# A change to a kernel

A Trainium2 kernel in raw Bass. Each change is traced through the code before it is run; then its result is given, and at the end why.

## The inputs

From the reference program:

~~~python
kernel_name = 'mk_xattn_ffn_d1_seqx_r4_076a68'
~~~

The reference program's inputs, by name, type and shape:

~~~text
x: float32 [4, 512, 1024]
ctx_4096: float32 [4, 64, 1024]
L0_xattn_Wq: float32 [1536, 1024]
L0_xattn_Wk: float32 [384, 1024]
L0_xattn_Wv: float32 [384, 1024]
L0_xattn_Wo: float32 [1024, 1536]
L0_ffn_gate_w: float32 [1024, 8]
L0_ffn_up_w: float32 [1024, 2048]
L0_ffn_down_w: float32 [2048, 1024]
L0_ffn_fc1_w: float32 [1024, 512]
L0_ffn_fc2_w: float32 [512, 1024]
L0_ffn_expert_w: float32 [512, 512]
L0_ffn_ln_gamma: float32 [1024]
L0_ffn_ln_beta: float32 [1024]
~~~

## The kernel

This version passes the check below. Parts that the changes do not touch are left out, as marked.

~~~python
import concourse.bass as bass
from concourse import mybir
from collections import namedtuple
from contextlib import ExitStack
def xattn_ffn_kernel(nc, x, xt, ctx, wqkv, wo, gate_w, up_w, down_w, fc1_w, fc2_w, expert_w, gamma, beta, out):
    f32 = mybir.dt.float32
    f32r = mybir.dt.float32r
    ALU = mybir.AluOpType
    ACT = mybir.ActivationFunctionType
    AX = mybir.AxisListType
    P = 128
    B, S, D = x.shape
    C = ctx.shape[2] // B
    T = S + C
    HD = 96
    E = wo.shape[0]
    H = E // HD
    KVE = (wqkv.shape[0] * P - E) // 2
    KV = KVE // HD
    G = H // KV
    F = up_w.shape[0] * P
    L = fc1_w.shape[0] * P
# ... lines 23 to 26 left out
    ST = S // P
    NT = T // P + 1
    QC, KC = E // P, KVE // P
    FC, LC = F // P, L // P
# ... lines 31 to 49 left out
    with es:
        SLOT = 2 * D
# ... lines 52 to 54 left out
        for first, n in PLAIN:
            with ExitStack() as at:
                if first:
                    at.enter_context(nc.sbuf_tensor(f"before_{first}_{n}", [P, first], f32))
                pieces[first, n] = at.enter_context(nc.sbuf_tensor(f"plain_{first}_{n}", [P, n], f32))
        MM = es.enter_context(nc.sbuf_tensor("operands", [P, 22 * SLOT + 1152], f32r))
        SF = es.enter_context(nc.sbuf_tensor("staging", [P, 10 * D], f32))
        ident = es.enter_context(nc.sbuf_tensor("ident", [P, P], f32))
        sm = es.enter_context(nc.sbuf_tensor("small", [P, 344], f32))
# ... lines 64 to 66 left out
        def plain(a, n):
            first, size = min((at for at in PLAIN if at[0] <= a and a + n <= sum(at)), key=lambda at: at[1])
            return pieces[first, size][:, a - first:a - first + n]
# ... lines 70 to 80 left out
        ve, rec, rt, nt1, rstd = (sm[:, 56 + 4 * i:60 + 4 * i] for i in range(5))
# ... lines 82 to 96 left out
        def past(s, v):
            s, base = s if isinstance(s, Later) else (s, 0)
            return s, base + v + credits[s.name][1]
        idle = es.enter_context(nc.semaphore("idle"))
# ... lines 101 to 108 left out
        def norm_z(tag, xn, last_free, first=(6, 7), tiles=False):
# ... lines 110 to 125 left out
            def load(e, src, b):
                e.wait_ge(*past(zl if tiles else zt, b * DK))
                e.sem_inc(idle, 1)
# ... lines 129 to 131 left out
            def dve_norm(e, b, by_tile=None, z=True):
                n = [0]
                def link(ins, last=True):
                    n[0] += 1
                    ins.then_inc(ch, 1)
                    if last:
                        e.wait_ge(*past(ch, b * LN_CHAIN + n[0]))
                        e.sem_inc(idle, 1)
                if not by_tile:
                    e.wait_ge(*past(ld, b * 16 + 16 - ld_first))
                    e.sem_inc(idle, 1)
                for t in range(ST):
                    if by_tile:
                        e.wait_ge(*past(ld_t[t], 16))
                        e.sem_inc(idle, 1)
# ... lines 147 to 152 left out
                if by_tile:
                    e.tensor_scalar(nmean, mv[:, :, 0], -1.0, None, ALU.mult).then_inc(cp, 1)
# ... lines 155 to 159 left out
                e.sem_inc(idle, 1)
                if by_tile:
                    e.tensor_copy(rt, rt_ps).then_inc(cp, 1)
                    e.wait_ge(*past(cp, 2))
                    e.sem_inc(idle, 1)
# ... lines 165 to 176 left out
            def act_center(e, t):
                e.wait_ge(*past(cp, 1))
                e.activation(xn[:, t, :], xn[:, t, :], ACT.Identity, bias=nmean[:, t:t + 1]).then_inc(cx, 1)
            def act_scale(e, t):
                e.wait_ge(*past(ch, LN_CHAIN))
                e.wait_ge(*past(cx, (t + 1) // 2))
                e.activation(xn[:, t, :], xn[:, t, :], ACT.Copy, scale=rstd[:, t:t + 1]).then_inc(zn, 1)
            def act_sqrt(e, b, to=rt):
                e.wait_ge(*past(ch, b * LN_CHAIN + 14))
                e.activation(to, rec, ACT.Sqrt).then_inc(sq, 1)
# ... lines 187 to 193 left out
            def act_hi(e, b, k):
# ... lines 195 to 199 left out
                e.activation(zhi[:, k, :], z_bank(b, k), ACT.Copy).then_inc(zh, 1)
# ... lines 201 to 282 left out
        def raw_high(e, n):
            e.wait_ge(*past(r_ld[ring(n)], 16 * ring_use(n) + 16))
            e.activation(raw_parts(n)[0], raw_half(n), ACT.Copy).then_inc(w_hia, 1)
# ... lines 286 to 302 left out
        def p0_sp(e):
# ... lines 304 to 310 left out
            e.sem_inc(idle, 1)
# ... lines 312 to 352 left out
        def p0_act(e):
            def staged_hi(n):
                e.wait_ge(*past(c_mm, n + 1))
                e.activation(c_stage[n][0], c_bank(n), ACT.Copy).then_inc(c_sh, 1)
# ... lines 357 to 409 left out
        def a_turned_load(e, b):
            e.wait_ge(*past(a_ch, b * LN_CHAIN + 2 * ST))
            e.sem_inc(idle, 1)
            e.dma_start(XT, xt.rearrange("b p k s -> (b p) k s")[bass.ds(b * P, P)]).then_inc(a_xt, 16)
        def a_moments_out(e, b):
            e.wait_ge(*past(a_ch, b * LN_CHAIN + LN_CHAIN))
            e.sem_inc(idle, 1)
            e.wait_ge(*past(a_cp, b + A_CP))
            e.sem_inc(idle, 1)
            for q, src in enumerate((mean, rstd)):
                e.dma_start(m_d[q * S:(q + 1) * S].rearrange("(p t) -> p t", t=ST), src).then_inc(a_ms, 16)
        def a_moments_in(e, b):
# ... lines 422 to 424 left out
            e.sem_inc(idle, 1)
            e.wait_ge(*past(a_ms, b * 32))
            e.sem_inc(idle, 1)
            e.dma_start(MR, m_d.partition_broadcast(P)).then_inc(a_mr, 16)
        def a_pool(e):
            def take_mean(k):
                e.tensor_tensor(XT[:, k, :], XT[:, k, :], MR[:, 0:S], ALU.subtract).then_inc(a_sub, 1)
            with e.Fori(1, B) as b:
# ... lines 433 to 435 left out
                for k in range(DK):
# ... lines 437 to 439 left out
                    e.tensor_tensor(XT[:, k, :], XT[:, k, :], MR[:, S:2 * S], ALU.mult).then_inc(a_mul, 1)
        def a_hi_next(e, b, k):
# ... lines 442 to 446 left out
            e.activation(zhi[:, k, :], XT[:, k, :], ACT.Copy).then_inc(a_zh, 1)
# ... lines 448 to 450 left out
        def a_sp(e):
            more = [[13], [14, 15, 16], [17, 18], [19, 20], [21, 22], [23]]
            for n in range(A_EV):
# ... lines 454 to 461 left out
                for k in [NF + q for q in (more[n] if n < len(more) else [])]:
# ... lines 463 to 465 left out
                    if (c, h) == (10, 0):
                        e.wait_ge(*past(c_st, 16 * C_ST))
                        e.sem_inc(idle, 1)
# ... lines 469 to 523 left out
        def a_hi_out(e, b, n):
# ... lines 525 to 528 left out
            e.activation(stage[r][0][:, 0:w], a_bank(n), ACT.Copy, scale=a_scale(n)).then_inc(a_sh, 1)
        def a_lo_out(e, b, n):
            w = NB if n < NQK else KVE
            e.wait_ge(*past(a_sh, b * A_EV + n + 1))
            e.scalar_tensor_tensor(stage[n % RS][1][:, 0:w], a_bank(n), a_scale(n), raw(stage[n % RS][0][:, 0:w]),
                                   ALU.mult, ALU.subtract).then_inc(a_ev, 1)
# ... lines 535 to 629 left out
        b_os = [sem(f"b_o_stored{r}", 16) for r in range(2 * G)]
# ... lines 631 to 655 left out
        def b_load_vc(e, g, p):
            for i, to in ((0, vp[p][0][0:C]), (0, vp[p][0][C:P]), (1, vp[p][1][0:C])):
                e.dma_start(raw(to[:, ST, 0:HD]), v_d[i][bass.ds(g * T + S, C), :]).then_inc(b_vc[p], 16)
        def b_sp_eng(e):
            def row_in(i, o):
# ... lines 661 to 663 left out
                e.sem_inc(idle, 1)
# ... lines 665 to 667 left out
            def turn(i, o):
                r = o % 2
                e.wait_ge(*past(b_oe, head(i, o) + 1))
                e.sem_inc(idle, 1)
                e.dma_start(s4[r], ou[o][HD:HD + 1, :].rearrange("o (p c) -> o p c", c=ST)).then_inc(b_s4[r], 16)
            def put_recip(i, o):
                r = o % 2
                e.wait_ge(*past(b_rcp, head(i, o) + 1))
                e.sem_inc(idle, 1)
                e.dma_start(sum_row(i, o).rearrange("(p c) -> p c", c=ST), r4[r]).then_inc(b_rs[r], 16)
            def spread(i, o):
                r = o % 2
                e.wait_ge(*past(b_rs[r], 16 * nth(i, o, 2) + 16))
                e.sem_inc(idle, 1)
                e.wait_ge(*past(b_om, head(i, o) - 1))
                e.sem_inc(idle, 1)
                e.dma_start(rb[r], sum_row(i, o).partition_broadcast(HD)).then_inc(b_bc[r], 16)
            def store(i, o):
                e.wait_ge(*past(b_om, head(i, o) + 1))
                e.sem_inc(idle, 1)
                e.dma_start(o_d[bass.ds(head(i, o) * HD, HD), :], ou[o][0:HD, :]).then_inc(b_os[o], 16)
            def body(i, last, first=False):
                for hh in range(2 * G):
# ... lines 691 to 696 left out
                    if a == 2 and not (last and p == 1):
                        e.wait_ge(*past(b_pt, g * (G * NT)))
                        e.sem_inc(idle, 1)
# ... lines 700 to 704 left out
                    if a == 0 and not (first and p == 0) and not (last and p == 1):
                        e.wait_ge(*past(b_st, g * (G * NT)))
                        e.sem_inc(idle, 1)
                        b_load_k(e, g + 1, 1 - p, 1)
                    if a == G - 1 and not last:
                        e.wait_ge(*past(b_st, g * (G * NT) + G * NT))
                        e.sem_inc(idle, 1)
# ... lines 712 to 731 left out
            e.sem_inc(idle, 1)
# ... lines 733 to 758 left out
        def b_pool(e):
# ... lines 760 to 766 left out
            def scale(i, o):
# ... lines 768 to 770 left out
                e.tensor_tensor(ou[o][0:HD, :], ou[o][0:HD, :], rb[r], ALU.mult).then_inc(b_om, 1)
# ... lines 772 to 906 left out
        def b_act(e):
# ... lines 908 to 920 left out
            def hi(i, o, j):
# ... lines 922 to 925 left out
                e.activation(pt[j][0][0:n], pst[j // 2][0:n], ACT.Copy).then_inc(b_hia, 1)
            def lower(i, o):
# ... lines 928 to 930 left out
                e.activation(pst[2][0:C], s_bank[(o * NT + ST) % 4][C:P], ACT.Copy).then_inc(b_lw, 1)
# ... lines 932 to 939 left out
            def out(i, o):
                e.wait_ge(*past(b_pt, head(i, o) * NT + NT))
                e.wait_ge(*past(b_os[o], 16 * nth(i, o, 2 * G)))
                e.activation(ou[o], o_bank(o), ACT.Copy).then_inc(b_oe, 1)
# ... lines 944 to 947 left out
            def wo_high(i, q, h):
                e.wait_ge(*past(wo_ld, (i * 2 + q) * 16 + 16))
                e.activation(wo_part(i, q, h * NB), wo_raw[:, h * NB:(h + 1) * NB], ACT.Copy).then_inc(wo_hi, 1)
# ... lines 951 to 1006 left out
        def b_dve(e):
# ... lines 1008 to 1015 left out
            def add(i, o):
                bank = s_bank[(o * NT + ST) % 4]
                e.wait_ge(*past(b_lw, head(i, o) + 1))
                e.tensor_tensor(bank[0:C], bank[0:C], pst[2][0:C], ALU.add).then_inc(b_ad, 1)
# ... lines 1020 to 1074 left out
        def xb_add(e, n):
# ... lines 1076 to 1078 left out
            beta_row, to = xb_tiles(n)
            e.tensor_tensor(to, XR, beta_row, ALU.add).then_inc(cc_xb, 1)
# ... lines 1081 to 1084 left out
        Z_EARLY = 6
        Z_LINKS = [3 * len(ts) + 6 for ts in Z_JOBS]
        Z_TURNS = [2 * len(ts) for ts in Z_JOBS]
        z_ld, z_ch, z_sq, z_dn, z_tn = (sem(f"z_{n}") for n in ("x1_loaded", "chain", "sqrt", "normalized", "turned"))
        z_tr = [sem(f"z_turned_stored{r}") for r in range(3)]
        def z_rows(j):
# ... lines 1091 to 1097 stand in the diff
            e.wait_ge(*past(cc_st, 16 * (ts[-1] + 1)))
            if j >= 2:
                e.wait_ge(*past(z_tn, sum(Z_TURNS[:j - 1] if j < Z_EARLY else Z_TURNS[:j])))
            e.dma_start(z_rows(j), x1_d[ts[0] * P:(ts[-1] + 1) * P, :].rearrange("(t p) d -> p t d", p=P)).then_inc(z_ld, 16)
        def z_norm(e, j):
            xn, nt = z_rows(j), len(Z_JOBS[j])
            n = [sum(Z_LINKS[:j])]
            def link(ins, last=True):
                n[0] += 1
                ins.then_inc(z_ch, 1)
                if last:
                    e.wait_ge(*past(z_ch, n[0]))
            e.wait_ge(*past(z_ld, 16 * j + 16))
            for t in range(nt):
                for h in range(2):
                    link(e.bn_stats(stats[:, t, h, :], xn[:, t, h * NB:(h + 1) * NB]), (t, h) == (nt - 1, 1))
# ... lines 1114 to 1126 left out
        def z_root(e, j):
            nt = len(Z_JOBS[j])
            e.wait_ge(*past(z_ch, sum(Z_LINKS[:j]) + 3 * nt + 2))
            e.activation(rt[:, 0:nt], rec[:, 0:nt], ACT.Sqrt).then_inc(z_sq, 1)
# ... lines 1131 to 1137 left out
        def z_stored(e, j):
            if j >= Z_EARLY:
                e.wait_ge(*past(z_tr[2], 64 * (j - Z_EARLY + 1)))
            elif j >= 0:
                e.wait_ge(*past(z_tr[j % 2], 128 * (j // 2 + 1)))
        def z_out(e, j):
            e.wait_ge(*past(z_tn, sum(Z_TURNS[:j + 1])))
            for t, n in enumerate(Z_JOBS[j]):
                b, s0 = n // ST, n % ST * P
                to = zt_d[32 * b:32 * b + 32, :].rearrange("j (u s) -> j u s", s=S)
                for a in range(4):
                    e.dma_start(to[:, :, s0 + 32 * a:s0 + 32 * a + 32],
                                z_turned(j)[32 * a:32 * a + 32, t, :].rearrange("j (u i) -> j u i", i=32)).then_inc(z_tr[2 if j >= Z_EARLY else j % 2], 16)
        NQ = 4
        FQ = D // NQ
        FB = 1
        exT = [mmf(Z0 + i * LC * L, LC * L) for i in range(2)]
        f2 = [[mmf(Z0 + 2 * LC * L + (2 * r + i) * LC * FQ, LC * FQ) for i in range(2)] for r in range(2)]
        ex_raw = SF[:, 0:LC * L]
        f2_raw = [SF[:, 2 * D:3 * D], SF[:, 3 * D:4 * D]]
        f_out = SF[:, 4 * D:5 * D]
        f_xld, f_xhi, f_xlo = (sem(f"fold_expert_{n}") for n in ("loaded", "hi", "lo"))
# ... lines 1160 to 1163 left out
        def f_load(e, i):
            if i > 1:
                e.wait_ge(*past(f_lo, i - 1))
            e.dma_start(f2_raw[i % 2], fc2_w[i]).then_inc(f_ld[i % 2], 16)
        def f_store(e, i):
            e.wait_ge(*past(f_ev, i + 1))
            e.dma_start(w_d.rearrange("(t p) n -> p t n", p=P)[:, :, i * FQ:(i + 1) * FQ],
                        f_out.rearrange("p (t n) -> p t n", t=LC)).then_inc(f_st, 16)
# ... lines 1172 to 1186 left out
        def f_expert_hi(e):
            e.wait_ge(*past(f_xld, 16))
            e.activation(exT[0], ex_raw, ACT.Copy).then_inc(f_xhi, 1)
        def f_fc2_hi(e, i):
# ... lines 1191 to 1193 left out
            e.activation(f2[i % 2][0], f2_raw[i % 2], ACT.Copy).then_inc(f_hi, 1)
        def f_evac(e, i):
            e.wait_ge(*past(f_mm, i + 1))
            e.wait_ge(*past(f_st, i * 16))
            e.activation(f_out, f_bank(i), ACT.Copy).then_inc(f_ev, 1)
        def f_expert_lo(e):
            e.wait_ge(*past(f_xhi, 1))
            e.tensor_tensor(exT[1], ex_raw, raw(exT[0]), ALU.subtract).then_inc(f_xlo, 1)
# ... lines 1202 to 1204 left out
        def c_load_unit(e, b, t, u):
            n = b * ST + t
            e.wait_ge(*past(cc_use, n * 4 + u - 3))
            e.sem_inc(idle, 1)
            src = o_d[bass.ds(b * E + u * CU * P, CU * P), t * P:(t + 1) * P]
            e.dma_start(raw(cu[u][1]), src.rearrange("(c p) s -> p c s", p=P)).then_inc(cc_ld[u], 16)
        def c_first_loads(e):
            e.wait_ge(*past(b_st, (NH - G) * NT))
            e.sem_inc(idle, 1)
            for r in range(2 * G):
                e.wait_ge(*past(b_os[r], H // (2 * G) * 16))
            for u in range(4):
                c_load_unit(e, 0, 0, u)
            e.wait_ge(*past(wo_lo, 2 * QC))
            c_load_x(e, 0)
            e.dma_start(xb_tiles(0)[0], beta.partition_broadcast(P)).then_inc(bet_l, 16)
        def c_load_x(e, n):
            e.dma_start(XR, x_r[bass.ds(n * P, P), :]).then_inc(cc_xl, 16)
# ... lines 1223 to 1240 stand in the diff
                    c_load_x(e, n)
                    xb_store(e, n - 1)
# ... lines 1243 to 1255 stand in the diff
            d_next_loads(e)
            e.wait_ge(*past(cc_x1, B * ST))
            e.sem_inc(idle, 1)
            e.dma_start(x1_d[(B * ST - 1) * P:B * ST * P, :], XR).then_inc(cc_st, 16)
            xb_store(e, LAST_C)
        def c_units_hi(e, n, units=range(4)):
            for u in units:
                e.wait_ge(*past(cc_ld[u], n * 16 + 16))
                e.activation(cu[u][0], raw(cu[u][1]), ACT.Copy).then_inc(cc_hi, 1)
        def c_units_lo(e, n, units=range(4)):
            for u in units:
                e.wait_ge(*past(cc_hi, n * 4 + u + 1))
                e.tensor_tensor(cu[u][1], raw(cu[u][1]), raw(cu[u][0]), ALU.subtract).then_inc(cc_lo, 1)
        def c_act(e):
            for n in range(B * ST):
                b, t = n // ST, n % ST
                if n == FB * ST:
# ... lines 1273 to 1281 left out
                if b == FB:
                    f_fc2_hi(e, t)
                    if t:
# ... lines 1285 to 1295 stand in the diff
        def c_bank0(n):
            return 2 * (n % 2)
        def c_step(e, n, t, k):
# ... lines 1299 to 1317 left out
        def c_dve(e):
            def tile(n):
                e.wait_ge(*past(cc_use, n * 4 + 4))
                e.wait_ge(*past(cc_xl, n * 16 + 16))
                e.tensor_tensor(XR, PS[:, c_bank0(n):c_bank0(n) + 2, :].rearrange("p b n -> p (b n)"), XR, ALU.add).then_inc(cc_x1, 1)
                xb_add(e, n)
            for n in range(B * ST - 1):
                b, t = n // ST, n % ST
                if b == FB:
# ... lines 1327 to 1335 left out
                if n == LAST_C - 2:
                    w_sum_op(e, 0, 5)
                    z_sum(e, 0, 5)
            z_sum(e, 0, 6)
# ... lines 1340 to 1349 stand in the diff
            for p in (6, 2):
                z_lo(e, 0, p)
                w_lo_op(e, 0, p)
# ... lines 1353 to 1355 left out
        NF5 = (FC + LC) // 4
        NIT = 2 * NF5
# ... lines 1358 to 1399 left out
        d_os = [later(b_os[i], 16 * heads) for i in range(7)]
        d_gw, d_gm, d_gl, d_gt = (sem(f"d_gate_{n}") for n in ("weights", "product", "staged", "turned"))
        d_gc, d_rst, d_rld = sem("d_gate_chain"), sem("d_gate_stored"), sem("d_gate_spread")
        GW = mmf(45056, DK * 2 * NE).rearrange("p (k e) -> p k e", k=DK)
# ... lines 1404 to 1413 stand in the diff
        def scaled(it):
            return it in GATED
# ... lines 1416 to 1424 left out
        def slot_free(e, n):
            if n < 0:
                if n >= -2:
                    e.wait_ge(*past(cc_x1, B * ST + n + 1))
                else:
                    e.wait_ge(*past(f_ev, NQ))
# ... lines 1431 to 1442 left out
        def wait_slot(e, g, p):
            if g > 0:
                e.wait_ge(*after_product(last_step(g - 1), p))
            elif p in (7, 6, 2, 3, 4):
                unit = {7: 1, 6: 2, 2: 3, 3: 4, 4: 4}[p]
                e.wait_ge(*past(cc_use, LAST_C * 4 + unit))
        def wait_z_slot(e, q, p):
            if q > 0:
                e.wait_ge(*after_product(NF5 * q - 1, p))
            elif p in (7, 2, 3, 4):
                e.wait_ge(*past(cc_use, LAST_C * 4 + {7: 1, 2: 2, 3: 3, 4: 4}[p]))
# ... lines 1454 to 1458 left out
        def w_done(e, g, p):
            if p in W_LO_V[g > 0]:
                e.wait_ge(*past(wlo_v, (len(W_LO_V[0]) + (g - 1) * len(W_LO_V[1]) if g else 0) + W_LO_V[g > 0].index(p) + 1))
            else:
                e.wait_ge(*past(wlo_g, (len(W_LO_G[0]) + (g - 1) * len(W_LO_G[1]) if g else 0) + W_LO_G[g > 0].index(p) + 1))
        def zt_load(e, to, b, h, signal):
            src = zt_d[32 * b:32 * b + 32, :].rearrange("j (k g s) -> j g k s", g=4, s=S)
            for g in range(4):
                e.dma_start(to[32 * g:32 * g + 32, :].rearrange("j (k s) -> j k s", s=S), src[:, g, h * HK:(h + 1) * HK, :]).then_inc(signal, 16)
# ... lines 1468 to 1477 left out
        def z_sum(e, q, p):
            to = zF[p]
# ... lines 1480 to 1488 stand in the diff
                m = e.tensor_tensor(to, B12, zF[1], ALU.subtract)
            elif p == 6:
                e.wait_ge(*past(zb_ld["b22"], 64 * q + 64))
                e.wait_ge(*past(zs_s, 4 * q + 1))
                m = e.tensor_tensor(to, B22, zF[5], ALU.subtract)
            elif p == 7:
                m = e.tensor_tensor(to, B22, B12, ALU.subtract)
            else:
                e.wait_ge(*past(za_ld[2], 64 * q + 64))
                e.wait_ge(*past(zs_s, 4 * q + 2))
                m = e.tensor_tensor(to, zF[2], zF[6], ALU.subtract)
            m.then_inc(zs_s, 1)
        def z_hi(e, q, p):
            if p in (1, 2, 3):
                e.wait_ge(*past(za_ld[p], 64 * q + 64))
            elif p == 5:
                e.wait_ge(*past(zs_s, 4 * q + 3))
            else:
                e.wait_ge(*past(zs_s, 4 * q + Z_SUMS.index(p) + 1))
            e.activation(zH[p], zF[p], ACT.Copy).then_inc(zh_s, 1)
        def z_lo(e, q, p):
            e.wait_ge(*past(zh_s, NP * q + Z_HI[q].index(p) + 1))
            if p in (6, 2):
                e.wait_ge(*past(zs_s, 4 * q + 4))
            e.tensor_tensor(zL[p], zF[p], raw(zH[p]), ALU.subtract).then_inc(zlo_v, 1)
# ... lines 1514 to 1520 left out
        def z_lo_pool(e, q, p):
            e.wait_ge(*past(zh_s, NP * q + Z_HI[q].index(p) + 1))
# ... lines 1523 to 1533 left out
        def w_stage(e, g):
            if g:
                e.wait_ge(*past(ws_s, 4 * g - 1))
            for to, q in ((A21, 2), (A22, 3)):
                e.dma_start(to.rearrange("p (c n) -> p c n", c=2), w_src(g, q)).then_inc(wb_ld, 16)
        def w_sum_op(e, g, p):
            to = wF[p]
# ... lines 1541 to 1555 left out
        def w_hi_op(e, g, p):
            if p in (1, 2, 4):
                e.wait_ge(*past(wa_ld[p], 16 * g + 16))
            else:
                e.wait_ge(*past(ws_s, 4 * g + W_SUMS.index(p) + 1))
            e.activation(wH[p], wF[p], ACT.Copy).then_inc(wh_s, 1)
        def w_lo_op(e, g, p):
            e.wait_ge(*past(wh_s, NP * g + W_HI.index(p) + 1))
            e.tensor_tensor(wL[p], wF[p], raw(wH[p]), ALU.subtract).then_inc(wlo_v, 1)
# ... lines 1565 to 1567 left out
        def d_first_loads(e, n):
            if n == LAST_C - 4:
                w_load_op(e, 0, 1)
            if n == LAST_C - 3:
                e.wait_ge(*past(f_lo, NQ))
# ... lines 1573 to 1578 left out
            if n == LAST_C - 1:
                e.wait_ge(*past(z_tn, sum(Z_TURNS[:Z_EARLY])))
# ... lines 1581 to 1589 left out
        def d_sp_eng(e):
            def gates_spread(b):
# ... lines 1592 to 1594 left out
                if b >= 2:
                    e.wait_ge(*h_ready(max(it for it in GATED if it < NF5), "21"))
# ... lines 1597 to 1698 left out
        def d_act(e):
            def square(it, part, h):
                n = squares(it, part)
                e.wait_ge(*summed(it, "c" + part))
# ... lines 1703 to 1711 stand in the diff
            w_hi_op(e, 0, 7)
            z_hi(e, 0, 3)
            for it in range(NIT):
                q, g = it // NF5, weights_of(it)
# ... lines 1716 to 1718 left out
                if it == NF5:
                    z_hi(e, 1, 3)
# ... lines 1721 to 1725 left out
                e.activation(O11, product_bank(it, 1), ACT.Copy).then_inc(d_s1, 1)
                if it in (0, NF5):
# ... lines 1728 to 1730 left out
                if it in FIRST_STEP:
                    w_hi_op(e, g, 4)
                if prepare:
                    w_hi_op(e, g + 1, 1)
                if it == NF5 - 1:
                    z_hi(e, 1, 1)
# ... lines 1737 to 1739 left out
                if prepare:
                    w_hi_op(e, g + 1, 5)
                    w_hi_op(e, g + 1, 6)
                if end:
                    for j in range(3, NPAIR):
                        e_weights_hi(e, 0, j)
                square(it, "11", O11)
                if prepare:
                    w_hi_op(e, g + 1, 2)
                if it == NF5 - 1:
                    z_hi(e, 1, 6)
                if end:
                    for n in range(3):
                        e_unit_hi(e, n)
                if not scaled(it):
                    square(it, "22", O22)
                if prepare:
                    w_hi_op(e, g + 1, 7)
                if it == NF5 - 1:
                    z_hi(e, 1, 5)
                    z_hi(e, 1, 7)
                    z_hi(e, 1, 2)
                if end:
                    for n in range(3, NU):
                        e_unit_hi(e, n)
                square(it, "12", O12)
                if it < 4:
                    z_root(e, Z_EARLY + it)
                if prepare:
                    w_hi_op(e, g + 1, 3)
            assert scaled(NIT - 1)
        def d_dve(e):
            def gate_out(b):
                e.wait_ge(*past(d_gm, b + 1))
                e.wait_ge(*past(d_gt, b))
                for t in range(ST):
                    m = e.tensor_copy(gT[t], PS[0:2 * NE, gate_bank(NF5 * (b // 2) + b % 2), t * P:(t + 1) * P])
                m.then_inc(d_gl, 1)
            def gate_chain(b):
                n = [0]
                def link(ins):
                    n[0] += 1
                    ins.then_inc(d_gc, 1)
                    e.wait_ge(*past(d_gc, GC * b + n[0]))
# ... lines 1784 to 1786 left out
                link(e.tensor_tensor(g8, gsum[:, :, 0:NE], gsum[:, :, NE:2 * NE], ALU.add))
                for t in range(ST):
                    link(e.max(gtop[:, t, :], g8[:, t, :]))
                link(e.tensor_tensor(rw[:, b * ST:(b + 1) * ST], gtop[:, :, 0], gtop[:, :, 1], ALU.add))
                assert n[0] == GC
            def weighted(it, h, r):
                e.wait_ge(*past(d_rld, 16 * (2 * (it // NF5) + 2)))
                for c in range(2):
                    half = h[:, c * NB:(c + 1) * NB].rearrange("m (t p) -> m t p", t=ST)
                    m = e.tensor_tensor(half, half, RW_T[r], ALU.mult)
                m.then_inc(d_wt, 1)
            def u_sums(it):
                e.wait_ge(*after_product(it, 6))
                e.wait_ge(*past(d_s1, it + 1))
                e.wait_ge(*past(d_os[1], 16 * it))
                e.wait_ge(*past(d_hs, 5 * it))
# ... lines 1803 to 1808 stand in the diff
                e.tensor_tensor(O12, product_bank(it, 5), O22, ALU.add).then_inc(d_sm, 1)
            def h11(it):
                e.wait_ge(*after_product(it, 2))
                e.tensor_tensor(O11, product_bank(it, 2), O11, ALU.add).then_inc(d_sm, 1)
            def h22(it):
                e.wait_ge(*after_product(it, 7))
                e.wait_ge(*past(d_os[3], 16 * it))
                e.tensor_tensor(O21, product_bank(it, 7), O22, ALU.add).then_inc(d_sm, 1)
                e.wait_ge(*summed(it, "u+p7"))
                e.tensor_tensor(O22, product_bank(it, 7), O12, ALU.add).then_inc(d_sm, 1)
# ... lines 1819 to 1821 left out
            def h12(it):
                e.wait_ge(*after_product(it, 3))
                e.wait_ge(*summed(it, "c22"))
                e.tensor_tensor(O12, product_bank(it, 3), O12, ALU.add).then_inc(d_sm, 1)
            def h21(it):
                e.wait_ge(*after_product(it, 4))
                e.wait_ge(*summed(it, "u+p7"))
                e.tensor_tensor(O21, product_bank(it, 4), O21, ALU.add).then_inc(d_sm, 1)
# ... lines 1830 to 1832 left out
            def add(it, n, to, a, b, op):
# ... lines 1834 to 1837 left out
                e.tensor_tensor(to, a, b, op).then_inc(d_hs, 1)
            def add_1(it):
                e.wait_ge(*h_ready(it, "11"))
                e.wait_ge(*h_ready(it, "22"))
                add(it, 1, OM1, O11, O22, ALU.add)
            def add_2_3(it):
                e.wait_ge(*h_ready(it, "12"))
                add(it, 2, OM2, O12, O22, ALU.add)
                add(it, 3, O12, O12, O11, ALU.subtract)
            def add_4_5(it):
                e.wait_ge(*h_ready(it, "21"))
                add(it, 4, OM5, O11, O21, ALU.add)
                add(it, 5, O21, O21, O22, ALU.subtract)
            for it in range(NIT):
                q, dc, g = it // NF5, it % NF5, weights_of(it)
                prepare, end = it + 1 in FIRST_STEP, it == NIT - 1
                if it:
                    h21(it - 1)
                if dc in (1, 2):
                    gate_out(2 * q + dc - 1)
                if it == NF5:
                    z_sum(e, 1, 4)
                    z_lo(e, 1, 6)
                    z_lo(e, 1, 2)
                if it:
                    add_2_3(it - 1)
                    add_4_5(it - 1)
                if dc in (1, 2):
                    gate_chain(2 * q + dc - 1)
                if it == 0:
                    z_lo(e, 0, 7)
                    w_lo_op(e, 0, 7)
                if it == NF5:
# ... lines 1871 to 1879 stand in the diff
                if it == NF5:
                    z_lo(e, 1, 3)
                if prepare:
                    w_sum_op(e, g + 1, 6)
                    w_lo_op(e, g + 1, 5)
# ... lines 1885 to 1887 left out
                if it == NF5 - 1:
                    z_sum(e, 1, 6)
                    z_lo(e, 1, 1)
                h11(it)
                h22(it)
                if prepare:
# ... lines 1894 to 1901 stand in the diff
                    z_turn(e, Z_EARLY + it)
                add_1(it)
                if prepare:
                    w_sum_op(e, g + 1, 3)
                    w_lo_op(e, g + 1, 6)
                    w_lo_op(e, g + 1, 2)
                    w_lo_op(e, g + 1, 7)
# ... lines 1909 to 1925 left out
        NPR = B * ST // 2
        NPAIR = (FC + LC) // 4
        EU = NPAIR
        NPASS = len(PASSES)
        W_BASE = [[4096, 6144, 40960, 8192, 10240], [24576 + 2048 * j for j in range(NPAIR)]]
        U_BASE = [43008, 36864, 38144, 39424, 20480, 21760]
        NU = len(U_BASE)
        Y_BASE = [12288 + D * i for i in range(8)] + [34816, 35840, 23040, 45056, 0, D, 2 * D, 3 * D]
        EU_W = EU * P
        Y = [plain(a, D) for a in Y_BASE]
        eu = [[mmf(a + i * EU_W, EU_W) for i in range(2)] for a in U_BASE]
        early = [plain(46080 + 12 * i, 12).rearrange("p (h s) -> p h s", h=2) for i in range(NPR)]
        stg = [SF[:, r * D:(r + 1) * D] for r in range(3)]
        gam = SF[:, 3 * D:4 * D]
        NX = 5
        x1b = [SF[:, (5 + r) * D:(6 + r) * D] for r in range(NX)]
# ... lines 1942 to 1945 left out
        e_hi, e_lo, e_use = sem("e_h_hi"), sem("e_h_lo"), sem("e_unit_used", NU)
        e_va, e_aa = sem("e_sums_by_dve"), sem("e_sums_by_act")
        e_ch, e_sq, e_post = sem("e_chain"), sem("e_sqrt"), sem("e_post", NX)
        e_gb, e_st = sem("e_gamma"), sem("e_stored")
# ... lines 1950 to 1956 stand in the diff
            return plain(W_BASE[s % 2][j] + D, D)
        def sums_v(s, pr):
# ... lines 1959 to 1978 left out
        def e_weights_add(e, s, j):
            if PASSES[s] in SECOND_OF:
                m = staged_before(s) * NPAIR + j
                to = w_plain(s, j)
                e.wait_ge(*past(ew_ld[j], 16 * s + 16))
                e.wait_ge(*past(ew_sg[m % 3], 16 * (m // 3) + 16))
                e.tensor_tensor(to, to, stg[m % 3], ALU.subtract if PASSES[s] in (4, 3) else ALU.add).then_inc(ew_ad, 1)
        def e_weights_hi(e, s, j):
# ... lines 1987 to 1989 left out
            e.activation(w_half(s, j, 0), w_plain(s, j), ACT.Copy).then_inc(ew_hi, 1)
# ... lines 1991 to 1993 left out
        def e_unit_load(e, n):
            g, u = n // 2, n % 2
            s, pr = g // NPR, g % NPR
            i = [k for k in STORED_AS if STORED_AS[k] == PASSES[s]][0]
            if n >= NU:
                e.wait_ge(*past(e_use, n - NU + 1))
            if u == 0 and pr % ST == 0:
                e.wait_ge(*past(d_os[i], 16 * NF5 * (pr // ST + 1)))
            q, t = pr // ST, pr % ST
            src = hm_d[PASSES[s] - 1][q * P:(q + 1) * P, u * EU * S:(u + 1) * EU * S].rearrange("p (c t n) -> p t c n", c=EU, t=ST)[:, t]
            e.dma_start(raw(eu[n % NU][1]).rearrange("p (c n) -> p c n", c=EU), src).then_inc(e_ld[n % NU].sem, 16)
        def e_unit_hi(e, n):
            e.wait_ge(*past(e_ld[n % NU], 16 * (n // NU) + 16))
            e.activation(eu[n % NU][0], raw(eu[n % NU][1]), ACT.Copy).then_inc(e_hi, 1)
        def e_unit_lo(e, n):
            e.wait_ge(*past(e_hi, n + 1))
            e.tensor_tensor(eu[n % NU][1], raw(eu[n % NU][1]), raw(eu[n % NU][0]), ALU.subtract).then_inc(e_lo, 1)
        NUNITS = 2 * NPR * NPASS
# ... lines 2012 to 2025 left out
        def e_x1_load(e, i):
            e.wait_ge(*past(e_post, i - NX + 1))
            row = ln_tile(i)[1] * P
            e.dma_start(x1b[i % NX], xb_d[row:row + P, :]).then_inc(e_xl[i % NX].sem, 16)
        def e_first_loads(e):
# ... lines 2031 to 2036 left out
            e_unit_load(e, 0)
            e.wait_ge(*after_product(NIT - 1, 6))
            for n in range(1, 4):
                e_unit_load(e, n)
            e.wait_ge(*after_product(NIT - 1, 2))
            for n in range(4, NU):
                e_unit_load(e, n)
# ... lines 2044 to 2049 stand in the diff
                            e.wait_ge(*past(zs_s, 8))
                            e.wait_ge(*past(ws_s, 4 * NW))
                        e_weights_load(e, s + 1, j)
# ... lines 2053 to 2056 left out
                    e.dma_start(gam, gamma.partition_broadcast(P)).then_inc(e_gb, 16)
                if s == 2 and pr == 4:
                    e.wait_ge(*past(cc_xs, 16 * B * ST))
# ... lines 2060 to 2066 stand in the diff
        def e_pe(e):
            for g in range(NPR * NPASS):
                s, pr = g // NPR, g % NPR
# ... lines 2070 to 2088 left out
        def e_act(e):
            def sums(g):
# ... lines 2091 to 2094 left out
                if PASSES[s] == 2:
                    if g == 0:
                        e.wait_ge(*past(ws_s, 4 * NW))
                    e.activation(y1[:, lo_cols], bank, ACT.Copy).then_inc(e_aa, 1)
                    e.activation(y1[:, hi_cols], bank, ACT.Copy, scale=-1.0).then_inc(e_aa, 1)
                if PASSES[s] == 4:
                    e.activation(y0[:, lo_cols], bank, ACT.Copy).then_inc(e_aa, 1)
# ... lines 2102 to 2109 stand in the diff
                e.dma_start(out_r[row * P:(row + 1) * P, :], y).then_inc(e_st, 16)
            for g in range(NPR * NPASS):
                s, pr = g // NPR, g % NPR
# ... lines 2113 to 2116 left out
                if 2 * g + NU < NUNITS:
                    e_unit_hi(e, 2 * g + NU)
# ... lines 2119 to 2121 left out
                if 2 * g + NU + 1 < NUNITS:
                    e_unit_hi(e, 2 * g + NU + 1)
# ... lines 2124 to 2129 left out
        def e_dve(e):
            def norm(i):
# ... lines 2132 to 2134 left out
                def link(ins, last=True):
                    n[0] += 1
                    ins.then_inc(e_ch, 1)
                    if last:
                        e.wait_ge(*past(e_ch, E_CHAIN * i + n[0]))
                if i < NPR:
                    link(e.bn_stats(early[pr][:, 1, :], y[:, hi_cols]))
                else:
                    link(e.bn_stats(early[pr][:, 0, :], y[:, lo_cols]))
                link(e.bn_aggr(mv[:, 0, :], early[pr]))
                link(e.tensor_scalar(ve[:, 0:1], mv[:, 0, 1:2], EPS, None, ALU.add))
# ... lines 2146 to 2155 stand in the diff
            def sums(g):
                s, pr = g // NPR, g % NPR
                m = PASSES[s]
                bank, y0, y1 = PS[:, pr, :], Y[NPR + pr], Y[pr]
                def add(y, op=ALU.add):
# ... lines 2161 to 2167 left out
                if m == 4:
                    add(y1[:, lo_cols])
                if m == 1:
                    add(y0[:, lo_cols])
# ... lines 2172 to 2211 left out
        def _(e):
# ... lines 2213 to 2215 left out
            e.sem_inc(idle, 1)
# ... lines 2217 to 2222 left out
        def _(e):
            for s, credit in credits.values():
                if credit:
                    e.sem_inc(s, credit)
# ... lines 2227 to 2296 left out
~~~

## The check

Each version is built for the chip and then run in the instruction-level simulator with its race detector on. The run must end, and the outputs must be finite and agree with the reference within bounds. A version can fail by a data race, a semaphore race, a deadlock, NaN or inf, wrong values, a read of memory that it has not written, or a refusal by the build. The simulator fills memory that was never written with NaN and refuses most reads of bytes that still belong to an earlier tile.

## Change 1, to the kernel above

~~~diff
--- before.py
+++ after.py
@@ -1091,7 +1091,12 @@
             to = (plain(8 * D, SLOT), plain(10 * D, SLOT))[j % 2] if j < Z_EARLY else SF[:, D:2 * D]
             return to.rearrange("p (t d) -> p t d", d=D)
         def z_turned(j):
-            to = (plain((4 if j < 4 else 36) * D, SLOT), plain((6 if j < 4 else 38) * D, SLOT))[j % 2] if j < Z_EARLY else SF[:, 2 * D:3 * D]
+            if j < 4:
+                to = (plain(4 * D, SLOT), plain(6 * D, SLOT))[j % 2]
+            elif j < Z_EARLY:
+                to = SF[:, (6 + 2 * (j % 2)) * D:(8 + 2 * (j % 2)) * D]
+            else:
+                to = SF[:, 2 * D:3 * D]
             return to.rearrange("p (t d) -> p t d", d=D)
         def z_load(e, j):
             ts = Z_JOBS[j]
@@ -1223,18 +1228,18 @@
         LAST_C = B * ST - 1
         def c_sp_eng(e):
             def tiles(b, t0):
-                if b == FB:
-                    e.dma_start(ex_raw, expert_w).then_inc(f_xld, 16)
-                for r in range(2 * G):
-                    e.wait_ge(*past(b_os[r], b * (H // (2 * G) * 16) + H // (2 * G) * 16))
-                    e.sem_inc(idle, 1)
                 for t in range(t0, ST):
                     n = b * ST + t
-                    for u in range(0 if n != 1 else 3, 4):
-                        c_load_unit(e, b, t, u)
                     e.wait_ge(*past(cc_x1, n))
                     e.sem_inc(idle, 1)
                     e.dma_start(x1_d[bass.ds(n * P - P, P), :], XR).then_inc(cc_st, 16)
+                    if n == FB * ST - 1:
+                        e.dma_start(ex_raw, expert_w).then_inc(f_xld, 16)
+                        f_load(e, 0)
+                    if b == FB and t + 1 < NQ:
+                        f_load(e, t + 1)
+                    if n < LAST_C:
+                        next_units(n + 1, (0,))
                     e.wait_ge(*past(cc_st, n * 16))
                     e.sem_inc(idle, 1)
                     e.wait_ge(*past(cc_xb, n))
@@ -1243,13 +1248,24 @@
                     if n == XB_MOVES:
                         e.wait_ge(*past(f_st, 16 * NQ))
                         e.dma_start(xb_tiles(n)[0], beta.partition_broadcast(P)).then_inc(bet_l, 16)
-                    if b == FB:
-                        f_load(e, t)
-                        if t:
-                            f_store(e, t - 1)
+                    if b == FB and t:
+                        f_store(e, t - 1)
                     if b == FB + 1 and t == 0:
                         f_store(e, NQ - 1)
+                    if n < LAST_C:
+                        next_units(n + 1, (1, 2))
                     d_first_loads(e, n)
+                    if n < LAST_C:
+                        next_units(n + 1, (3,))
+            def next_units(n, units):
+                b, t = n // ST, n % ST
+                if t == 0 and 0 in units:
+                    for r in range(2 * G):
+                        e.wait_ge(*past(b_os[r], b * (H // (2 * G) * 16) + H // (2 * G) * 16))
+                        e.sem_inc(idle, 1)
+                for u in units:
+                    c_load_unit(e, b, t, u)
+            c_load_unit(e, 0, 1, 3)
             tiles(0, 1)
             for b in range(1, B):
                 tiles(b, 0)
@@ -1285,11 +1301,15 @@
                         f_evac(e, t - 1)
                 if n == (FB + 1) * ST:
                     f_evac(e, NQ - 1)
+                if n == LAST_C:
+                    z_hi(e, 0, 1)
+                    w_hi_op(e, 0, 1)
+                    w_hi_op(e, 0, 5)
+                    z_hi(e, 0, 6)
+                    z_hi(e, 0, 5)
                 if n >= 5 and n % 2 == 1:
                     z_out(e, (n - 5) // 2)
-            z_hi(e, 0, 1)
-            w_hi_op(e, 0, 1)
-            w_hi_op(e, 0, 5)
+            w_hi_op(e, 0, 6)
         def c_pool(e):
             for n in range(1, B * ST):
                 c_units_lo(e, n, range(4) if n > 1 else (2, 3))
@@ -1340,10 +1360,10 @@
             z_lo(e, 0, 1)
             z_sum(e, 0, 7)
             w_sum_op(e, 0, 6)
-            w_lo_op(e, 0, 5)
             w_sum_op(e, 0, 7)
             w_lo_op(e, 0, 1)
             z_lo(e, 0, 5)
+            w_lo_op(e, 0, 5)
             tile(LAST_C)
             z_sum(e, 0, 4)
             w_sum_op(e, 0, 3)
@@ -1404,10 +1424,10 @@
         gTs = sm[:, 216:216 + P]
         gT = [gTs[32 * t:32 * t + 2 * NE, :] for t in range(ST)]
         GC = 7
-        Z_SUMS, Z_HI = [5, 6, 7, 4], ([1, 5, 6, 2, 7, 3, 4], [1, 6, 5, 7, 2, 3, 4])
+        Z_SUMS, Z_HI = [5, 6, 7, 4], ([1, 6, 5, 2, 7, 3, 4], [1, 6, 5, 7, 2, 3, 4])
         Z_LO = ([1, 5, 6, 2, 7, 3], [1, 5, 6, 2, 7, 3])
         W_SUMS, W_HI = [5, 6, 7, 3], [1, 5, 6, 2, 7, 3, 4]
-        W_LO_V, W_LO_G = ([5, 1, 6, 2, 7, 3], [5, 1, 6, 2, 7]), ([4], [3, 4])
+        W_LO_V, W_LO_G = ([1, 5, 6, 2, 7, 3], [5, 1, 6, 2, 7]), ([4], [3, 4])
         SUM = {"u": 1, "u+p5": 2, "c11": 3, "u+p7": 4, "c22": 5, "c12": 6, "c21": 7}
         def summed(it, what):
             return past(d_sm, 7 * it + SUM[what])
@@ -1480,9 +1500,6 @@
             wait_z_slot(e, q, p)
             if q == 0 and p in (5, 6):
                 e.wait_ge(*past(z_tn, sum(Z_TURNS[:Z_EARLY])))
-            if q == 0 and p == 6:
-                z_stored(e, Z_EARLY - 2)
-                z_stored(e, Z_EARLY - 1)
             if p == 5:
                 e.wait_ge(*past(zb_ld["b12"], 64 * q + 64))
                 e.wait_ge(*past(za_ld[1], 64 * q + 64))
@@ -1703,9 +1720,6 @@
                 e.activation(h, h, ACT.Relu).then_inc(d_rl, 1)
                 e.wait_ge(*past(d_rl, n))
                 e.activation(h, h, ACT.Square).then_inc(d_sq, 1)
-            z_hi(e, 0, 5)
-            z_hi(e, 0, 6)
-            w_hi_op(e, 0, 6)
             z_hi(e, 0, 2)
             w_hi_op(e, 0, 2)
             z_hi(e, 0, 7)
@@ -1803,6 +1817,8 @@
                 if it == 0:
                     e.wait_ge(*past(cc_xs, 16 * B * ST))
                     e.wait_ge(*past(cc_st, 16 * B * ST))
+                    z_stored(e, Z_EARLY - 2)
+                    z_stored(e, Z_EARLY - 1)
                 e.tensor_tensor(O22, product_bank(it, 6), O11, ALU.add).then_inc(d_sm, 1)
                 e.wait_ge(*summed(it, "u"))
                 e.wait_ge(*past(d_os[2], 16 * it))
@@ -1871,9 +1887,9 @@
                     z_lo(e, 1, 7)
                 if prepare:
                     w_sum_op(e, g + 1, 5)
+                u_sums(it)
                 if it == NF5 - 1:
                     z_sum(e, 1, 5)
-                u_sums(it)
                 if it == 0:
                     z_lo(e, 0, 3)
                     w_lo_op(e, 0, 3)
@@ -1894,8 +1910,8 @@
                     w_sum_op(e, g + 1, 7)
                     w_lo_op(e, g + 1, 1)
                 if it == NF5 - 1:
+                    z_lo(e, 1, 5)
                     z_sum(e, 1, 7)
-                    z_lo(e, 1, 5)
                 h12(it)
                 if it < 4:
                     z_norm(e, Z_EARLY + it)
@@ -1950,7 +1966,7 @@
         e_xl = [later(s, 48 * heads) for s in b_vc] + [later(s, 16 * NH // 2) for s in b_s4 + b_rs[:1]]
         SUMS_V = [0, 1, 2, 1, 1, 2, 1]
         SUMS_A = [2, 1, 0, 1, 0, 0, 0]
-        E_CHAIN, E_ROOT = 9, 4
+        E_CHAIN, E_ROOT = 6, 5
         def w_half(s, j, hf):
             return mmf(W_BASE[s % 2][j] + hf * D, D)
         def w_plain(s, j):
@@ -2044,6 +2060,9 @@
         def e_sp_eng(e):
             for g in range(NPR * NPASS):
                 s, pr = g // NPR, g % NPR
+                if g == 0:
+                    e_unit_load(e, NU)
+                    e_unit_load(e, NU + 1)
                 if s + 1 < NPASS:
                     for j in PREP.get(pr, ()):
                         if s == 0 and j == 0:
@@ -2060,7 +2079,7 @@
                     for i in range(NX):
                         e_x1_load(e, i)
                 for n in (2 * g + NU, 2 * g + NU + 1):
-                    if n < NUNITS:
+                    if g and n < NUNITS:
                         e_unit_load(e, n)
                 if norm_after(g - 2) is not None and norm_after(g - 2) + NX < NT_E:
                     e_x1_load(e, norm_after(g - 2) + NX)
@@ -2102,8 +2121,15 @@
                 if PASSES[s] == 3:
                     e.activation(y0[:, hi_cols], bank, ACT.Copy).then_inc(e_aa, 1)
             def root(i):
+                def link(ins, n):
+                    ins.then_inc(e_sq, 1)
+                    e.wait_ge(*past(e_sq, 4 * i + n))
                 e.wait_ge(*past(e_ch, E_CHAIN * i + E_ROOT))
-                e.activation(rt[:, 0:1], rec[:, 0:1], ACT.Sqrt).then_inc(e_sq, 1)
+                e.wait_ge(*past(e_post, i))
+                link(e.activation(rt[:, 0:1], rec[:, 0:1], ACT.Sqrt), 1)
+                link(e.activation(nt1[:, 0:1], rt[:, 0:1], ACT.Square), 2)
+                link(e.activation(nt1[:, 0:1], nt1[:, 0:1], ACT.Copy, bias=1.5, scale=rec[:, 1:2]), 3)
+                link(e.activation(rstd[:, 0:1], nt1[:, 0:1], ACT.Copy, scale=rt[:, 0:1]), 4)
             def out_store(i):
                 e.wait_ge(*past(e_post, i + 1))
                 y, row = ln_tile(i)
@@ -2146,10 +2172,7 @@
                 link(e.reciprocal(rec[:, 0:1], ve[:, 0:1]))
                 link(e.tensor_scalar(rec[:, 1:2], ve[:, 0:1], -0.5, None, ALU.mult), False)
                 link(e.scalar_tensor_tensor(y, y, mv[:, 0, 0:1], gam, ALU.subtract, ALU.mult))
-                e.wait_ge(*past(e_sq, i + 1))
-                link(e.scalar_tensor_tensor(nt1[:, 0:1], rt[:, 0:1], rt[:, 0:1], rec[:, 1:2], ALU.mult, ALU.mult))
-                link(e.tensor_scalar(nt1[:, 0:1], nt1[:, 0:1], 1.5, None, ALU.add))
-                link(e.tensor_tensor(rstd[:, 0:1], rt[:, 0:1], nt1[:, 0:1], ALU.mult))
+                e.wait_ge(*past(e_sq, 4 * i + 4))
                 e.wait_ge(*past(e_xl[i % NX], 16 * (i // NX) + 16))
                 e.scalar_tensor_tensor(y, y, rstd[:, 0:1], x1b[i % NX], ALU.mult, ALU.add).then_inc(e_post, 1)
                 assert n[0] == E_CHAIN
~~~

### Trace

1. The hunks in order:
- `z_turned`: jobs 4 and 5 move from plain 36D..40D to SF 6D..10D.
- `c_sp_eng`: the loads of `ex_raw`, `f_load` and the `cu` units come earlier, the `cu` units through `next_units`.
- `c_act`: the first `z_hi`/`w_hi_op` calls move into trip n = LAST_C, ahead of the last `z_out`.
- `c_dve`: `w_lo_op(0,5)` goes after `z_lo(0,5)`.
- Tables: `Z_HI[0]` becomes [1,6,5,2,7,3,4], and `W_LO_V[0]` starts 1,5.
- `z_sum`: two `z_stored` waits leave p = 6 and reappear in `u_sums` at it = 0.
- `d_act`: the moved calls go.
- `d_dve`: `u_sums` now precedes `z_sum(1,5)`, and `z_lo(1,5)` precedes `z_sum(1,7)`.
- E phase: `E_CHAIN, E_ROOT = 6, 5`; two unit loads are hoisted at g = 0; `root` takes the Newton step onto ACT, with four `e_sq` counts per tile.

2. `z_turned` for j = 4, 5: SF is `10 * D` wide, and (6+2·1)D..(8+2·1)D ends at 10D, so it is in bounds. Could something overwrite it before its DMA ends? `u_sums` now waits `z_stored(4)` and `z_stored(5)` before writing O22. ACT writes O11 earlier, in `e.activation(O11, product_bank(it, 1), ACT.Copy)`. The lines that place O11 and the waits in front of that write are left out, so this stays open.

3. SP loads. For n = 1, `c_load_unit(e, 0, 1, 3)` waits cc_use 4+3-3 = 4, which is step 0 complete. In trip n = 1, `next_units(2,(0,))` waits 8+0-3 = 5, unit 0 of step 1. Could this wait be for work behind it on SP? Step 1's units are already issued, so PE can reach 5. In trip 14, units 0 to 3 of step 15 wait 57, 58, 59 and 60, all in step 14, whose units were issued in trip 13. At n = 3, `next_units(4,(0,))` carries the `b_os` waits for batch 1 before its load from `o_d`. The order holds.

4. `f_load`. f_load(0) goes at n = 3, f_load(1) at n = 4, f_load(2) at n = 5 with f_lo ≥ 1, and f_load(3) at n = 6 with f_lo ≥ 2. These now stand ahead of `c_load_x(n)`. ACT issues `f_fc2_hi(e, t)` at n = 4+t, so its inputs are issued a trip earlier. The place of the f_lo producer is left out, and no cycle shows in the printed lines.

5. ACT at n = 15: z_hi 1, w_hi 1, w_hi 5, z_hi 6, z_hi 5, then z_out(5), w_hi 6. Does z_hi agree with `Z_HI[0]`? Its order 1, 6, 5, then 2, 7, 3 in `d_act` gives the table's prefix. z_hi(0,6) waits zs_s 2 and z_hi(0,5) waits zs_s 3. DVE's prefix is z_sum 5, z_sum 6, z_lo 1, z_sum 7, ..., z_lo 5. z_lo(0,1) waits zh_s 1, the first ACT item. z_sum(0,7) comes before z_lo(0,5), so zs_s 3 can arrive before zh_s 3 is awaited. No cycle for q = 0. The pair w_lo 1, w_lo 5 also matches `W_LO_V[0]`.

6. The same question for q = 1, at it = NF5-1 on DVE. The new code is:
`z_lo(e, 1, 5)` then `z_sum(e, 1, 7)`.
`z_lo` first executes `e.wait_ge(*past(zh_s, NP * q + Z_HI[q].index(p) + 1))`. `Z_HI[1] = [1, 6, 5, 7, 2, 3, 4]`, so the target is NP + 3, the third z_hi of q = 1.

7. Which increments bring zh_s to NP + 3? In `d_act`, trip NF5-1 issues `z_hi(e, 1, 1)`, later `z_hi(e, 1, 6)`, then `z_hi(e, 1, 5)`, `z_hi(e, 1, 7)`, `z_hi(e, 1, 2)`. The third is z_hi(1,5). The ones behind it are in the same ACT instruction stream and cannot pass its wait.

8. What does z_hi(1,5) await? `elif p == 5: e.wait_ge(*past(zs_s, 4 * q + 3))`, so zs_s ≥ 7. Each `z_sum` does `m.then_inc(zs_s, 1)`. After q = 0 (sums 5, 6, 7, 4) the count is 4. For q = 1, z_sum(1,5) gives 5, z_sum(1,6) gives 6, z_sum(1,7) gives 7, and z_sum(1,4) at it = NF5 gives 8. The E phase's `past(zs_s, 8)` confirms a total of eight.

9. Can zs_s reach 7 otherwise? The seventh increment is z_sum(1,7), which now stands immediately behind z_lo(1,5) in the DVE stream; z_sum(1,4) is further behind. So DVE waits zh_s NP+3, ACT waits zs_s 7, and the only source of the seventh increment is behind DVE's wait. The Trainium skill's overview says each engine has its own instruction stream and synchronizes only through semaphores, so nothing else lets DVE past the wait. The old order, z_sum(1,7) then z_lo(1,5), had no such loop. Credits change base values of both sides alike and do not supply an increment.

10. Is the point reached? `u_sums` ahead of `z_sum(1,5)` only needs products and d_s1. z_sum(1,6), z_lo(1,1), h11 and h22 need zh_s NP+1, which z_hi(1,1) supplies, and products. So, absent an earlier fault, DVE arrives and stops.

11. E phase. The links number bn_stats, bn_aggr, ve, reciprocal, the -0.5 product, and the centring: six, equal to E_CHAIN. `rec[:, 1:2]` is the fifth, equal to E_ROOT. ACT computes rt·(1.5 - 0.5·ve·rt²), each link waited, and DVE reads rstd after e_sq 4i+4. `e_post ≥ i` guards the reuse of rstd. At g = 0, units NU and NU+1 wait e_use 1 and 2, supplied by PE with pass 0 weights already loaded. This part closes.

12. The certain fault is the cycle between DVE and ACT at it = NF5-1, independent of timing. The possible race on SF 6D..10D at it = 0 would be met earlier, but it depends on unseen placement. The forecast is a hang: z_lo(1,5) waits for z_hi(1,5), which waits for z_sum(1,7), which is queued behind z_lo(1,5).

Verdict before the run: it deadlocks (chance of passing: 3 in 100).

### Result

The version deadlocked.

~~~text
DeadlockException: Deadlock detected!
simulate(): machine quiescent with 15 timeline(s) still parked — deadlock:
  Core 0: ACT waits for DVE, DVE waits for ACT.
  The program has branches, so an instruction said to be still to come may never run.
  Core 0: ACT is stuck at I-5831 (Activation, kernel.py:1525): z_sums (Sem213) is 6 and must be >= 7. 
~~~

## Trying a fix

Step 9 found this cycle. The message shows ACT at kernel.py:1525 with `z_sums` at 6, needing 7: four sums of q = 0 plus `z_sum(e, 1, 5)` and `z_sum(e, 1, 6)`. The seventh, `z_sum(e, 1, 7)`, must again precede `z_lo(e, 1, 5)`.

~~~diff
--- before.py
+++ after.py
@@ -1911,6 +1911,6 @@
                     w_lo_op(e, g + 1, 1)
                 if it == NF5 - 1:
+                    z_sum(e, 1, 7)
                     z_lo(e, 1, 5)
-                    z_sum(e, 1, 7)
                 h12(it)
                 if it < 4:
~~~

`z_sum(e, 1, 7)` needs no low half of operand 5, so DVE can raise `z_sums` to 7, ACT can run `z_hi(e, 1, 5)`, and `z_lo(e, 1, 5)` gets its count. For q = 0 the order is already this one. The q = 1 calls follow the it = 0 writes near SF 6D..10D, so a race there would likely have shown. The new E phase has not been exercised yet; its six links and four root counts agree, which leaves a moderate risk. Chance of passing: 84 in 100.

The patched version passed the check.

The run confirms that restoring the order of `z_sum(e, 1, 7)` and `z_lo(e, 1, 5)` removes the deadlock, and that the simulator meets no second fault, also in the E phase; the patched version was not run on a chip. The patch cures the cycle without a new wait. It gives up only the swap of these two calls. The change's other hunks stay, though none was tested alone.

## Why change 1 failed

The deciding rule is that a wait must not stand ahead of its only supplier in one engine's stream, also when the wait reaches that supplier through another engine. It comes from the code and the Trainium skill's architecture overview: each engine has its own instruction stream and synchronizes only through semaphores. Before the change, the same waits were safe through the order of the two DVE calls. A chip would hang too (not run).

The trace in hindsight. Steps 6 to 9 decided it. Step 10 is false in saying that `u_sums` "only needs products and d_s1": the printed code also waits `d_os[1]`, `d_hs` and `d_os[2]`, and `h22` waits `d_os[3]`. Its list for the calls after that is short too: `z_sum(e, 1, 6)` also waits `zb_ld["b22"]` and `zs_s`. The verdict does not change: the first run's count shows that DVE got past `z_sum(e, 1, 6)`, and the message has DVE waiting for ACT.

Step 2's doubt about SF 6D..10D rested on left-out lines. The patched version keeps the moved `z_turned` buffers and the `z_stored` waits in `u_sums`, and it passed, so the simulator found no race there.

Step 3's statement that step 1's units are already issued, step 4's unseen `f_lo` producer and step 11's "pass 0 weights already loaded" also lean on lines not printed. The patched version leaves those lines of the change in place, so its pass shows no simulator fault from them.

To carry over. When two calls on one engine swap places, follow each wait of the call now first through the other engine's stream, and check that no increment it needs comes from the call now behind it. Count the semaphore up to that point in the pass concerned, because here the q = 0 order was safe and the q = 1 order was not.
